# A change to a kernel

A Trainium2 kernel in raw Bass. Each change is traced through the code before it is run; then its result is given, and at the end why.

## The inputs

From the reference program:

~~~python
kernel_name = 'mk_flamingo_gated_d1_seqx_r4_f1fa02'
~~~

The reference program's inputs, by name, type and shape:

~~~text
x: float32 [4, 512, 512]
ctx_2048: float32 [4, 512, 512]
g_xattn: float32 [1]
g_ffn: float32 [1]
L0_xattn_ln_w: float32 [512]
L0_xattn_ln_b: float32 [512]
L0_xattn_wq: float32 [2048, 512]
L0_xattn_wq_scale: float32 []
L0_xattn_q_in_scale: float32 [512]
L0_xattn_wqx: float32 [2048, 512]
L0_xattn_wqx_scale: float32 []
L0_xattn_qx_in_scale: float32 [512]
L0_xattn_wk: float32 [1024, 512]
L0_xattn_wk_scale: float32 []
L0_xattn_k_in_scale: float32 [512]
L0_xattn_wv: float32 [1024, 512]
L0_xattn_wv_scale: float32 []
L0_xattn_v_in_scale: float32 [512]
L0_xattn_w_kv_x: float32 [2048, 512]
L0_xattn_qln_w: float32 [128]
L0_xattn_qln_b: float32 [128]
L0_xattn_kln_w: float32 [128]
L0_xattn_kln_b: float32 [128]
L0_xattn_qxln_w: float32 [128]
L0_xattn_qxln_b: float32 [128]
L0_xattn_kxln_w: float32 [128]
L0_xattn_kxln_b: float32 [128]
L0_xattn_wproj: float32 [512, 4096]
L0_xattn_proj_w_scale: float32 []
L0_xattn_proj_in_scale: float32 []
L0_xattn_proj_smooth: float32 [4096]
L0_ffn_w_gate_up: float32 [4096, 512]
L0_ffn_w_down: float32 [512, 2048]
~~~

## The kernel

This version passes the check below. Parts that the changes do not touch are left out, as marked.

~~~python
from contextlib import ExitStack
import concourse.bass as bass
from concourse import mybir
ALU = mybir.AluOpType
ACT = mybir.ActivationFunctionType
AX = mybir.AxisListType.X
F32 = mybir.dt.float32
F16 = mybir.dt.float16
BF16 = mybir.dt.bfloat16
U16 = mybir.dt.uint16
RMAX = bass.bass_isa.ReduceOp.max
EPS = 1e-5
MAGIC = 12582912.0
NB, S, DM, D, NG = 4, 512, 512, 128, 8
NT = NB * 4
NIT = NB * NG
SLOTS = 16
NSLOT = NIT * SLOTS
NHC = NIT * 4
VSCALE = 2.0 ** -14
PSCALE = 2.0 ** 11
HEAD_VEC = [0, 0, 1, 1, 2, 3]
HEAD_ORDER = [0, 4, 1, 5, 2, 3]
RATIO_OF = [0, 0, 1, 1, 2, 3]
FIRST, PAST = -26, NSLOT + 20
PVLAG = 9
PVS = ((0,), (1, 2), (3,), ())
GEMM_AT = 9
TILES = ((0, 0), (0, 1), (1, 0), (1, 1), (2, 0), (2, 1), (3, 0), (3, 1))
HEADS_AT = (10, 12, 14, 16, 18, 22)
FACTORS_AT = 6
TILE_LOAD = (-8, -4, -3, -1, -13, -12)
RAMP_LOAD = (-27, -26, -25, -20, -20, -19)
W0_AT = -22
PREP = {"mean": 2, "near": 3, "far": 4, "hi": 5, "lo": 6}
KV_AT = {"spread": 3, "whole": 4, "fac": 5}
KV_PREP = {"part": 2, "mid": 6, "hi": 7, "lo": 8}
STORE_W = 10
POOL_HI = 2
ACT_NORM = 2 * 4
WG_AT, CAT_AT, X2_AT = (448, 490), (474, 498), 507
RAMP = -4
OUT_AT = {"clip": 17, "field": 18, "step": 19, "add": 20, "sub": (21, 23), "store": 26}
JOBS_FROM = 92
SCALE_AT = {"sum": 218, "whole": 228, "fac": 229}
FLAG_AT = {"sum": 366, "whole": 372, "fac": 373}
X_AT = {
    "load": (1, 2, 3, 4),
    "stats": (6, 8, 9, 10),
    "rstd": (10,),
    "norm": (13, 14, 15, 16),
    "turn": (19, 24, 35, 51),
    "ctx": (62, 63, 64, 65),
    "quant": tuple(28 + k * 19 // 10 for k in range(40)),
    "bound": (70, 72, 74, 76),
    "cxp": (82,),
    "cxs": (83,),
    "cxw": (84,),
    "cxf": (85,),
    "mid": (90, 92, 94, 96),
    "parts": (104, 104, 104, 104),
}
EARLY = (0, 8, 16, 24, 31)
SPLIT = (23, 29)
COLS = [(0, 256, 0), (256, 512, 1), (512, 640, 2), (640, 768, 3)]
def tiles_at(n, step=0):
    it, j = divmod(n - GEMM_AT + 2 * SLOTS, SLOTS)
    return [(it, *TILES[j // 2])] if j % 2 == step and 0 <= it < NIT else []
def heads_at(n):
    out = []
    for o in range(6):
        it, j = divmod(n - HEADS_AT[o] + SLOTS, SLOTS)
        if j == 0 and 0 <= it < NIT:
            out.append((it, o))
    return out
def place_of(it, t):
    return it * 6 + (t if it < 2 else (t + 2) % 6)
def load_slot(it, t):
    return RAMP_LOAD[t] if it == 1 else (it - 2) * SLOTS + TILE_LOAD[t]
def tiles_of(n, after):
    return [(it, t) for it in range(1, NG) for t in (4, 5, 0, 1, 2, 3) if load_slot(it, t) == n - after]
def prep_at(n, what):
    return [(it, t) for it, t in tiles_of(n, PREP[what]) if t < 4]
def kv_prep_at(n, what):
    return [(it, t) for it, t in tiles_of(n, KV_PREP[what]) if t >= 4]
def kv_at(n, what):
    return [it for it in range(1, NG) if n == load_slot(it, 4) + KV_AT[what]]
def x_steps(n, what):
    b, at = divmod(n, NG * SLOTS)
    if not 0 <= b < NB - 1:
        return []
    return [(b + 1, t) for t, when in enumerate(X_AT[what]) if when == at]
def out_at(n):
    hc, t = divmod(n - PVLAG, 4)
    return [hc] if 0 <= hc < NHC and t == 2 else []
def pairs_at(n, when):
    pair, j = divmod(n - when, 8)
    return [pair] if j == 0 and 0 <= pair < NHC // 2 else []
def stored(pairs, i):
    return 16 * ((pairs - i + 2) // 3)
SUMS = [("sum", "wgu", j, j) for j in range(32)] + [("sum", "wd", j, 32 + j) for j in range(16)]
SPLITS = [("split", "wp", j, j) for j in range(32)]
TERNS = [("tern", "wgu", j, j) for j in range(32)] + [("tern", "wd", j, 32 + j) for j in range(16)]
JOBS = SUMS + SPLITS[:8] + [("scale", None, 0, 0)] + TERNS[:20]
JOBS += [t for i in range(4) for t in SPLITS[8 + 6 * i:14 + 6 * i] + TERNS[20 + i:21 + i]] + TERNS[24:]
JOB_SPANS = ((92, 231, 56), (232, 233, 1), (236, 288, 20), (288, 362, 28), (362, 442, 24))
K0 = 6 * NG
LAST_SPLIT = max(m for m, job in enumerate(JOBS) if job[0] == "split")
LAST_SUM = max(m for m, job in enumerate(JOBS) if job[0] == "sum")
def job_slots():
    at, m = {}, 0
    for first, last, count in JOB_SPANS:
        at.update({first + k * (last - first) // count: m + k for k in range(count)})
        m += count
    at[JOBS_FROM - 4] = -1
    return at
JOB_AT = job_slots()
def job_tables():
    value, before = {}, {}
    count = {}
    store, summed = {}, {}
    def up(name, m):
        count[name] = count.get(name, 0) + (16 if name.startswith(("l_st", "raw")) else 1)
        value[name, m] = count[name]
# ... lines 125 to 128 left out
        before[m] = (store.get(i), summed.get(i))
# ... lines 130 to 143 left out
JV, JB = job_tables()
def wait_b_n(q, tiles):
    q.wait_ge("b_n", min(tiles, ACT_NORM))
    q.wait_ge("b_na", tiles - ACT_NORM)
# ... lines 148 to 170 left out
BANK, OLDER, RAMP_LAST = ring_tables()
def xy_value(b, kt, v):
    return v * 4 + kt + 1 if b == 0 else 16 * b + 4 * kt + v + 1
def xq_value(b, v):
    return v + 1 if b == 0 else 4 + 8 * (b - 1) + 4 + v + 1
class Queue:
    def __init__(self, engine, name, sems):
        self.e, self.name, self.sems = engine, name, sems
        self.passed, self.links = {}, 0
    def wait_ge(self, sem, value):
        if value > self.passed.get(sem, 0):
            self.passed[sem] = value
            self.e.wait_ge(self.sems[sem], value)
    def done(self, instruction):
        self.links += 1
        instruction.then_inc(self.sems[self.name], 1)
        self.e.wait_ge(self.sems[self.name], self.links)
SEMS = (
    "const x_ld ctx_ld w_ld0 w_ld1 raw_ld0 raw_ld1 raw_ld2 w_st0 w_st1 cat_st0 cat_st1 cat_st2 l_st0 l_st1 "
    "wg_ld wd_ld wpl_ld cat_ld0 cat_ld1 x2_ld0 x2_ld1 o_st0 o_st1 "
    "pre_v pre_p pre_a pre_h pre_r pre_f pre_w const_ready x_mv x_rs x_n x_tr xy x_w x_q "
    "cx_pt cxp cxs cxw cxf cx_md cx_hi cx_lo wxp wxs wxw wxf wx_pt wm wc w_hi w_dn gf "
    "ga gb vh vx_lo a_st b_st a_rs b_rs a_n b_n b_na hd_tr y32 hd_hi hd_lo "
    "scores mx exp rc sc hi lo tr0 tr1 tr2 tr3 pv o_y o_c o_w o_q "
    "l_sum l_r l_ar l_sc l_t1 l_t2 l_hi l_lo l_ab l_fr l_fa flag "
    "id_b pj x1 f_mv f_rs h1b h1_tr h1t gu sl hh hx h2m hq m3 h2_tr hqt dn fin "
    "pe_own dve_own act_own pool_own sp_own"
).split()
def flamingo(nc, x, ctx, w4, wkv, lnp, insc, hln, smooth, scal, wp, wgu, wd, ident, out):
    ws = nc.dram_tensor("ws", (NG, 128, 8192), F16, kind="Internal").ap()
    catd = nc.dram_tensor("catd", (NB, 128, 32, S), F16, kind="Internal").ap()
    wpld = nc.dram_tensor("wpld", (128, 32, 512), F16, kind="Internal").ap()
    wgt = nc.dram_tensor("wgt", (128, 32, 512), BF16, kind="Internal").ap()
    wdt = nc.dram_tensor("wdt", (128, 16, 512), BF16, kind="Internal").ap()
    with ExitStack() as top:
        psum = top.enter_context(nc.psum_tensor("psum", [128, 8, 512], F32))
        def sbt(stack, name, shape, dt):
            return stack.enter_context(nc.sbuf_tensor(name, shape, dt))
        c = lambda name, shape, dt=F32: sbt(top, name, shape, dt)
        idf = c("idf", [128, 128])
# ... lines 211 to 213 left out
        ratio = c("ratio", [128, 4, 6])
# ... lines 215 to 221 left out
        wmean, magic = c("wmean", [128, 3, 5]), c("magic", [128, 1])
# ... lines 223 to 230 left out
        raw = [c(f"raw{i}", [128, 768]) for i in range(3)]
# ... lines 232 to 278 left out
        SB = lambda n: psum[:, n % 4, :]
        OB = psum[:, 4, :]
        PJ = lambda T: psum[:, 2 if T == 1 else 0, :]
        TR = psum[:, 1, :].bitcast(BF16)
        DN = psum[:, 2, :]
        AB = [(psum[:, 3, :], psum[:, 4, :]), (psum[:, 5, :], psum[:, 6, :])]
        TR2 = psum[:, 7, :].bitcast(BF16)
        WBANK = lambda it: psum[:, BANK["W", it] if it else 4, 0:128]
        CBANK = lambda b: psum[:, BANK["C", b] if b else 4, 128:256]
        XBANK = lambda b, kt: psum[:, BANK["X", 4 * b + kt], :] if b > 0 else psum[:, kt, :]
        def out_place(hc):
            it, s = divmod(hc, 4)
            b, g = divmod(it, NG)
            return it, s, b, s // 2 * 16 + g * 2 + s % 2
        def pt_part(n):
            return pt[n // 4 % 2][:].rearrange("p u t s -> p (u t) s")[:, :, n % 4 * 128:(n % 4 + 1) * 128]
        s = {name: top.enter_context(nc.semaphore("s_" + name)) for name in SEMS}
        def attention_over(q):
            wait_b_n(q, NIT * 4)
            for name, value in (("pv", NHC), ("o_q", NHC), ("lo", NSLOT), ("hi", NSLOT), ("exp", NSLOT),
                                ("vx_lo", NIT * 4), ("hd_lo", NIT * 6), ("a_n", NIT * 4),
                                ("x_q", xq_value(NB - 1, 3)),
                                ("tr0", NSLOT * 4), ("tr1", NSLOT * 4), ("tr2", NSLOT * 4), ("tr3", NSLOT * 4),
                                ("cat_st0", stored(NHC // 2, 0)), ("cat_st1", stored(NHC // 2, 1)),
                                ("cat_st2", stored(NHC // 2, 2))):
                q.wait_ge(name, value)
        def weights_over(q):
            q.wait_ge("gb", NIT * 4)
            q.wait_ge("cx_lo", NB * 4)
            q.wait_ge("l_ab", JV["l_ab", LAST_SPLIT])
            for m in (len(JOBS) - 2, len(JOBS) - 1):
                q.wait_ge(f"l_st{(K0 + m) % 2}", JV[f"l_st{(K0 + m) % 2}", m])
        def sp_program(handle):
            q = Queue(handle, "sp_own", s)
            e = q.e
            def load_x(b, t):
                q.wait_ge("cx_lo", 4 * b)
                e.dma_start(xt[:, t, :], x[b * S + t * 128:b * S + (t + 1) * 128, :]).then_inc(s["x_ld"], 16)
            def load_ctx(b, kt):
                q.wait_ge("x_tr", 4 * b + 4)
                e.dma_start(xt[:, kt, :], ctx[b][:, kt, :]).then_inc(s["ctx_ld"], 16)
            def load_raw(it, t):
                k = place_of(it, t)
                q.wait_ge("w_dn", k - 2)
                src = wkv[it][:, (t - 4) * 512:(t - 3) * 512] if t >= 4 else w4[it][:, t * 768:(t + 1) * 768]
                e.dma_start(raw[k % 3][:, 0:src.shape[1]], src).then_inc(s[f"raw_ld{k % 3}"], 16)
            def store_w(it, k):
                cols = slice(k * 1024, (k + 1) * 1024)
                q.wait_ge("w_dn", it * 6 + 6)
                e.dma_start(ws[it][:, cols], wbt[:, it % 2, cols]).then_inc(s[f"w_st{it % 2}"], 16)
            def load_w(it, k):
                cols = slice(k * 1024, (k + 1) * 1024)
                q.wait_ge("gb", (it - 1) * 4)
                q.wait_ge(f"w_st{it % 2}", 128 * (NG // 2))
                e.dma_start(wbt[:, it % 2, cols], ws[it % NG][:, cols]).then_inc(s[f"w_ld{it % 2}"], 16)
            def turn(n):
                q.wait_ge("hi", n + 1)
                q.wait_ge("lo", n + 1)
                q.wait_ge("pv", n // 4 - 1)
                e.dma_start_transpose(pt_part(n), pp[n % 4][:].rearrange("p u t -> p (u t)")).then_inc(s[f"tr{n % 4}"], 16)
            def load_job(m):
# ... lines 340 to 343 left out
                if m < 2:
                    q.wait_ge("w_dn", K0)
                elif JOBS[m - 2][0] == "sum":
                    q.wait_ge("l_sum", JV["l_sum", m - 2])
                elif JOBS[m - 2][0] == "tern":
                    q.wait_ge("l_t2", JV["l_t2", m - 2])
                elif JOBS[m - 2][0] == "split":
                    q.wait_ge("l_ab", JV["l_ab", m - 2])
                e.dma_start(raw[k % 2][:, 0:512], late_src[src][:, j, :]).then_inc(s[f"raw_ld{k % 2}"], 16)
            def store_job(m):
                what, src, j, _ = JOBS[m]
                i = (K0 + m) % 2
                if what == "tern":
                    q.wait_ge("l_t2", JV["l_t2", m])
                    dst = wgt if src == "wgu" else wdt
                    e.dma_start(dst[:, j, :], raw[i][:, 512:768].bitcast(BF16)).then_inc(s[f"l_st{i}"], 16)
                elif what == "split":
                    q.wait_ge("l_lo", JV["l_lo", m])
                    e.dma_start(wpld[:, j], raw[i][:, 512:768].bitcast(F16)).then_inc(s[f"l_st{i}"], 16)
            def load_cat(u):
                b, h = divmod(u, 2)
                if u >= 2:
                    q.wait_ge("pj", 2 * (u - 2) + 2)
                for i in range(3):
                    q.wait_ge(f"cat_st{i}", stored((b + 1) * NG * 2, i))
                e.dma_start(cat[u % 2][:], catd[b][:, :, h * 256:(h + 1) * 256]).then_inc(s[f"cat_ld{u % 2}"], 16)
            def load_cat_part(u, k):
                q.wait_ge("gb", (NIT - 1 + u) * 4)
                for i in range(3):
                    q.wait_ge(f"cat_st{i}", stored(NG * 2, i))
                e.dma_start(cat[u][:, 4 * k:4 * k + 4, :], catd[0][:, 4 * k:4 * k + 4, u * 256:(u + 1) * 256]).then_inc(
                    s[f"cat_ld{u}"], 16)
            def load_x2(T):
                q.wait_ge("x1", T - 1)
                e.dma_start(xr2[T % 2], x[T * 128:(T + 1) * 128, :]).then_inc(s[f"x2_ld{T % 2}"], 16)
            def load_wg(c):
                q.wait_ge("gb", (NIT - NG * (c < 8)) * 4)
                for m in (len(JOBS) - 2, len(JOBS) - 1):
                    q.wait_ge(f"l_st{(K0 + m) % 2}", JV[f"l_st{(K0 + m) % 2}", m])
                e.dma_start(wgs[:, c // 4, c % 4 * 1024:(c % 4 + 1) * 1024].rearrange("p (c n) -> p c n", c=2),
                            wgt[:, 2 * c:2 * c + 2, :]).then_inc(s["wg_ld"], 16)
# ... lines 385 to 448 left out
        def pe_program(handle):
            q = Queue(handle, "pe_own", s)
            e = q.e
            def read(kind, i):
# ... lines 453 to 463 left out
                elif kind == "W":
                    q.wait_ge("wxf", i + 1)
                elif kind == "C":
                    q.wait_ge("cxf", i + 1)
                else:
                    q.wait_ge("l_sc" if kind == "S" else "flag", 1)
            def free_bank(use):
                if use in OLDER:
                    read(*OLDER[use])
            def w_whole(it):
                if it:
                    free_bank(("W", it))
                else:
                    q.wait_ge("cxf", 1)
                q.wait_ge("wxs", it + 1)
                e.matmul(WBANK(it), ones[:], spread[:], start=True, stop=True).then_inc(s["wxw"], 1)
            def c_whole(b):
                if b:
                    free_bank(("C", b))
                q.wait_ge("cxs", b + 1)
                e.matmul(CBANK(b), ones[:], spread[:], start=True, stop=True).then_inc(s["cxw"], 1)
            def scale_whole():
                free_bank(("S", 0))
                q.wait_ge("l_r", 1)
                e.matmul(psum[:, BANK["S", 0], 0:2], ones[:], wsc[:, 0:2], start=True, stop=True).then_inc(s["l_ar"], 1)
            def flag_whole():
                free_bank(("F", 0))
                q.wait_ge("l_fr", 1)
                e.matmul(psum[:, BANK["F", 0], 0:1], ones[:], lsum[:, 32:33], start=True,
                         stop=True).then_inc(s["l_fa"], 1)
            def x_turn(b, kt):
                bank = XBANK(b, kt)
                if b > 0:
                    free_bank(("X", 4 * b + kt))
                q.wait_ge("const", 96)
                for t in range(4):
                    q.wait_ge("x_n", 4 * b + t + 1)
                    ins = e.transpose(bank[:, t * 128:(t + 1) * 128], xt[:, t, kt * 128:(kt + 1) * 128], idf[:])
                ins.then_inc(s["x_tr"], 1)
            def gemm(it, tt, part):
                b, i, n = it // NG, it % 2, it * 4 + tt
                xv = xq[b % 2][:].bitcast(F16)
                if part == 0:
                    free_bank(("A", n))
                    if tt == 0:
                        if b == 0:
                            q.wait_ge("w_dn", it * 6 + (6 if it > 1 else 4))
                        else:
                            q.wait_ge(f"w_ld{i}", 128 * ((it - NG) // 2 + 1))
# ... lines 513 to 516 left out
                if part == 3 and tt == 0:
                    q.wait_ge("cx_lo", 4 * b + 4)
                    if b == 0:
                        q.wait_ge("w_dn", it * 6 + 6)
                bank = psum[:, BANK["A" if part < 2 else "B", n], :]
                ts = slice(tt * 128, (tt + 1) * 128)
# ... lines 523 to 537 left out
            def head(it, o):
                j, n = HEAD_ORDER[o], it * 6 + o
                free_bank(("T", n))
                bank = psum[:, BANK["T", n], :]
                if j < 4:
                    q.wait_ge("a_n", it * 4 + 4)
                else:
                    wait_b_n(q, it * 4 + 4)
                for tt in range(4):
                    ins = e.transpose(bank[:, tt * 128:(tt + 1) * 128], xh[it % 2][:, tt, j, :], idf[:])
                ins.then_inc(s["hd_tr"], 1)
            def scores(n):
                it, sl_ = divmod(n, SLOTS)
                att, h, st = sl_ // 8, sl_ // 4 % 2, sl_ % 4
                i, jq, jk = it % 2, att * 2 + h, 4 + att
                q.wait_ge("hd_lo", it * 6 + max(HEAD_ORDER.index(jq), HEAD_ORDER.index(jk)) + 1)
                q.wait_ge("lo", n - 3)
                if n < 4:
                    read(*RAMP_LAST[n])
                ss = slice(st * 128, (st + 1) * 128)
                for k, (u, w) in enumerate(((0, 0), (0, 1), (1, 0))):
                    ins = e.matmul(SB(n), qk[i][:, jq, u, ss], qk[i][:, jk, w, :], start=k == 0, stop=k == 2)
                ins.then_inc(s["scores"], 1)
            def pv(hc, t):
                it, att = hc // 4, hc % 4 // 2
                if t == 0:
                    for k in range(4):
                        q.wait_ge(f"tr{k}", 16 * (hc + 1))
                    q.wait_ge("vx_lo", it * 4 + 4)
                    q.wait_ge("o_y", hc)
                src, v = pt[hc % 2], vv[it % 3]
                for k, (u, w) in enumerate(((0, 0), (0, 1), (1, 0))):
                    ins = e.matmul(OB, v[:, t, u, att, :], src[:, w, t, :], start=t == 0 and k == 0, stop=t == 3 and k == 2)
                if t == 3:
                    ins.then_inc(s["pv"], 1)
# ... lines 573 to 593 left out
            def turn_h1(T):
                q.wait_ge("id_b", 1)
                q.wait_ge("h1b", T + 1)
                q.wait_ge("h1t", T)
                for kt in range(4):
                    ins = e.transpose(TR[:, kt * 128:(kt + 1) * 128], h1b[:, kt * 128:(kt + 1) * 128], idb[:])
                ins.then_inc(s["h1_tr"], 1)
            def gate_up(T, k):
                n = T * 4 + k
                pa, pu = AB[n % 2]
                q.wait_ge("h1t", T + 1)
                q.wait_ge("wg_ld", 256)
                q.wait_ge("hh", n - 1)
                for dst, c0 in ((pa, k * 512), (pu, 2048 + k * 512)):
                    for kt in range(4):
                        ins = e.matmul(dst, h1t[T % 2][:, kt, :], wgs[:, kt, c0:c0 + 512], start=kt == 0, stop=kt == 3)
                ins.then_inc(s["gu"], 1)
            def turn_h2(T, half_):
                n = T * 2 + half_
                q.wait_ge("hq", n + 1)
                q.wait_ge("hqt", n)
                for k in range(8):
                    c0 = half_ * 1024 + k * 128
                    ins = e.transpose(TR2[:, k * 128:(k + 1) * 128], hq[:, c0:c0 + 128], idb[:])
                ins.then_inc(s["h2_tr"], 1)
            def down(T):
                q.wait_ge("hqt", T * 2 + 2)
                q.wait_ge("wd_ld", 16)
                q.wait_ge("fin", T)
                q.wait_ge("x1", 2)
                for k in range(16):
                    ins = e.matmul(DN, hqt[T % 2][:, k, :], wds[:, k, :], start=k == 0, stop=k == 15)
                ins.then_inc(s["dn"], 1)
# ... lines 627 to 629 left out
            for n in range(FIRST, PAST):
# ... lines 631 to 645 left out
                for b, _ in x_steps(n, "cxw"):
# ... lines 647 to 652 left out
                if 0 <= k < len(EARLY) - 1:
                    q.wait_ge("lo", NSLOT)
                    project(0, EARLY[k], EARLY[k + 1])
            for T in range(NT + 2):
# ... lines 657 to 687 left out
        def dve_program(handle):
            q = Queue(handle, "dve_own", s)
            e = q.e
            def factor(bank, whole, fac, kind, n):
                q.wait_ge(kind + "w", n + 1)
                q.done(e.tensor_reduce(whole, bank, AX, ALU.max))
                q.done(e.tensor_scalar(whole, whole, 1e-30, None, ALU.max))
                q.done(e.reciprocal(fac, whole))
                e.tensor_scalar(fac, fac, 1024.0, None, ALU.mult).then_inc(s[kind + "f"], 1)
            def ctx_part(b, kt):
                q.wait_ge("ctx_ld", 64 * (b + 1))
                q.wait_ge("cxp", b)
                e.tensor_reduce(cpt[:, kt:kt + 1], xt[:, kt, :], AX, ALU.max,
                                apply_absolute_value=True).then_inc(s["cx_pt"], 1)
            def ctx_max(b):
                q.wait_ge("cx_pt", 4 * b + 4)
                e.tensor_reduce(cmx[:, b, 0:1], cpt[:], AX, ALU.max, apply_absolute_value=True).then_inc(s["cxp"], 1)
            def ctx_factor(b):
                factor(CBANK(b), cmx[:, b, 1:2], cfa[:, b:b + 1], "cx", b)
            def ctx_lo(b, kt):
                q.wait_ge("cx_hi", 4 * b + kt + 1)
                e.tensor_tensor(ctxh[:, 1, kt, :], xt[:, kt, :], ctxh[:, 0, kt, :], ALU.subtract).then_inc(s["cx_lo"], 1)
            def head_sums(it, t):
                k = place_of(it, t)
                r, h = raw[k % 3], 2 if t >= 4 else 5
                src = r[:, 0:512].rearrange("p (k n) -> p k n", k=2)[:, :, 0:128] if t >= 4 else \
                    r[:, 0:640].rearrange("p (k n) -> p k n", k=5)
                q.wait_ge(f"raw_ld{k % 3}", JV[f"raw_ld{k % 3}", k])
                q.wait_ge("wc", k - 2)
                return e.tensor_reduce(wmean[:, k % 3, 0:h], src, AX, ALU.add)
            def head_means(it, t):
                k = place_of(it, t)
                q.done(head_sums(it, t))
                e.scalar_tensor_tensor(wmean[:, k % 3, :], wmean[:, k % 3, :], -1.0 / D, ratio[:, t, 0:5],
                                       ALU.mult, ALU.mult).then_inc(s["wm"], 1)
            def kv_part(it, t):
                head_sums(it, t).then_inc(s["wx_pt"], 1)
                last = e.tensor_reduce(wmx[:, it, t - 2:t - 1], raw[place_of(it, t) % 3][:, 0:512], AX, ALU.max,
                                       apply_absolute_value=True)
                if t == 5:
                    q.done(last)
                    e.tensor_tensor(wmx[:, it, 0:1], wmx[:, it, 2:3], wmx[:, it, 3:4], ALU.max).then_inc(s["wxp"], 1)
            def kv_factor(it):
                k = place_of(it, 4) % 3
                factor(WBANK(it), wmx[:, it, 1:2], wfa[:, it:it + 1], "wx", it)
                q.wait_ge("wxf", it + 1)
                q.wait_ge("wx_pt", 2 * it + 2)
                e.tensor_scalar(wmean[:, k:k + 2, 0:2], wmean[:, k:k + 2, 0:2], -1.0 / D, wfa[:, it:it + 1],
                                ALU.mult, ALU.mult).then_inc(s["wm"], 2)
            def x_stats(b, t):
                if t == 0:
                    q.wait_ge("x_ld", 64 * (b + 1))
                q.wait_ge("x_rs", b)
                q.done(e.bn_stats(xst[:, t, :], xt[:, t, :]))
                e.bn_aggr(xmv[:, t, :], xst[:, t, :]).then_inc(s["x_mv"], 1)
            def x_norm(b, t):
                q.wait_ge("x_rs", b + 1)
                e.tensor_scalar(xt[:, t, :], xt[:, t, :], xmv[:, t, 0:1], xr[:, t, 3:4],
                                ALU.subtract, ALU.mult).then_inc(s["x_n"], 1)
            def to_e4m3(src, tmp, dst):
                q.done(e.tensor_scalar(src, src, 448.0, -448.0, ALU.min, ALU.max))
                q.done(e.tensor_scalar(tmp.bitcast(U16), src.bitcast(U16), 0x7F80, None, ALU.bitwise_and))
                q.done(e.tensor_scalar(tmp, tmp, 24.0, 0.375, ALU.mult, ALU.max))
                q.done(e.tensor_tensor(src, src, tmp, ALU.add))
                return e.tensor_tensor(dst, src, tmp, ALU.subtract)
            def x_quant(b, k):
# ... lines 754 to 767 left out
                elif step == 3:
                    e.tensor_tensor(src, src, tmp, ALU.add).then_inc(done, 1)
                else:
                    e.tensor_tensor(src.bitcast(F16), src, tmp, ALU.subtract).then_inc(s["x_q"], 1)
            def x_quant_first(v):
                q.wait_ge("xy", xy_value(0, 3, v))
                src = xq[0][:, v, :]
                tmp = pt[0][:, 0].rearrange("p t s -> p (t s)").bitcast(BF16)
                to_e4m3(src, tmp, src.bitcast(F16)).then_inc(s["x_q"], 1)
            def v_lo(it, tt):
                n, ix = it * 4 + tt, it % 3
                bank = psum[:, BANK["B", n], :]
                q.wait_ge("vh", n + 1)
                e.scalar_tensor_tensor(vv[ix][:, tt, 1], bank.rearrange("p (a b) -> p a b", a=2)[:, :, 128:256], VSCALE,
                                       vv[ix][:, tt, 0], ALU.mult, ALU.subtract).then_inc(s["vx_lo"], 1)
            def stats_a(it, tt):
                n = it * 4 + tt
                q.wait_ge("ga", n + 1)
                q.wait_ge("a_rs", n - 1)
                bank = psum[:, BANK["A", n], :].rearrange("p (a h i) -> p a i h", a=2, h=2)
                e.bn_stats(ast[n % 2][:, 0, :], bank[:, 0])
                e.bn_stats(ast[n % 2][:, 1, :], bank[:, 1]).then_inc(s["a_st"], 1)
            def stats_b(it, tt):
                n = it * 4 + tt
                q.wait_ge("gb", n + 1)
                q.wait_ge("b_rs", n - 1)
                bank = psum[:, BANK["B", n], :].rearrange("p (h i) -> p i h", h=2)
                e.bn_stats(bst[n % 2][:], bank[:, 0:128, :]).then_inc(s["b_st"], 1)
            def norm_a(it, tt):
                n = it * 4 + tt
                q.wait_ge("a_rs", n + 1)
                q.wait_ge("hd_tr", (it - 1) * 6)
                e.tensor_tensor(xh[it % 2][:, tt, 0:4, :], psum[:, BANK["A", n], :].rearrange("p (h i) -> p h i", h=4),
                                ars[n % 2][:, 1, :].unsqueeze(2).broadcast_to([128, 4, 128]),
                                ALU.mult).then_inc(s["a_n"], 1)
            def norm_b(it, tt):
                n = it * 4 + tt
                q.wait_ge("vh", n + 1)
                q.wait_ge("b_rs", n + 1)
                q.wait_ge("hd_tr", (it - 1) * 6)
                e.tensor_tensor(xh[it % 2][:, tt, 4:6, :],
                                psum[:, BANK["B", n], :].rearrange("p (h i) -> p h i", h=2)[:, :, 0:128],
                                brs[n % 2][:, 1, :].unsqueeze(2).broadcast_to([128, 2, 128]),
                                ALU.mult).then_inc(s["b_n"], 1)
            def row_max(n):
                q.wait_ge("scores", n + 1)
                q.wait_ge("exp", n - 7)
                e.tensor_reduce(nmx[:, n % 8:n % 8 + 1], SB(n), AX, ALU.max, negate=True).then_inc(s["mx"], 1)
            def recip(n):
                k = slice(n % 8, n % 8 + 1)
                q.wait_ge("exp", n + 1)
                e.reciprocal(psm[:, k], psm[:, k]).then_inc(s["rc"], 1)
            def lo(n):
                k = n % 4
                q.wait_ge("hi", n + 1)
                e.scalar_tensor_tensor(pp[k][:, 1, :], SB(n), prs[:, n % 8:n % 8 + 1], pp[k][:, 0, :],
                                       ALU.mult, ALU.subtract).then_inc(s["lo"], 1)
            def out_step(pair, step):
                y, tmp = cy[pair % 3][:], cc[:]
                q.wait_ge("o_c", pair + 1)
                q.wait_ge("o_w", 3 * pair + step)
                if step == 0:
                    q.wait_ge("o_q", 2 * pair)
                    ins = e.tensor_scalar(tmp.bitcast(U16), y.bitcast(U16), 0x7F80, None, ALU.bitwise_and)
                elif step == 1:
                    ins = e.tensor_scalar(tmp, tmp, 24.0, 0.375, ALU.mult, ALU.max)
                else:
                    ins = e.tensor_tensor(y, y, tmp, ALU.add)
                ins.then_inc(s["o_w"], 1)
# ... lines 837 to 849 left out
            def weight_sums():
                q.wait_ge("l_sum", JV["l_sum", LAST_SUM])
                q.done(e.tensor_reduce(wsc[:, 0:1], wsum[:, 0:32], AX, ALU.add))
                e.tensor_reduce(wsc[:, 1:2], wsum[:, 32:48], AX, ALU.add).then_inc(s["l_r"], 1)
            def weight_scales():
                q.wait_ge("l_ar", 1)
                for k, size in ((4, 4096 * 512), (5, 2048 * 512)):
                    q.done(e.tensor_scalar(wsc[:, k:k + 1], psum[:, BANK["S", 0], k - 4:k - 3], 1.0 / size, EPS, ALU.mult, ALU.max))
                e.reciprocal(wsc[:, 6:8], wsc[:, 4:6]).then_inc(s["l_sc"], 1)
            def low_sum():
                q.wait_ge("l_ab", JV["l_ab", LAST_SPLIT])
                e.tensor_reduce(lsum[:, 32:33], lsum[:, 0:32], AX, ALU.add).then_inc(s["l_fr"], 1)
            def low_flag():
                q.wait_ge("l_fa", 1)
                e.tensor_scalar(flag[:], psum[:, BANK["F", 0], 0:1], 0.0, None, ALU.not_equal).then_inc(s["flag"], 1)
            def residual(T):
# ... lines 866 to 868 left out
                q.wait_ge("fin", T - 2)
                e.scalar_tensor_tensor(xx[:], PJ(T), cproj[:], xr2[T % 2], ALU.mult, ALU.add).then_inc(s["x1"], 1)
                q.wait_ge("x1", T + 1)
                q.done(e.bn_stats(fst[:], xx[:]))
# ... lines 873 to 896 left out
            def quant_h(T):
# ... lines 898 to 904 left out
                for half_ in range(2):
                    part = slice(half_ * 1024, (half_ + 1) * 1024)
                    e.tensor_scalar(hh[:, part], hh[:, part], m[:, 1:2], MAGIC, ALU.mult, ALU.add).then_inc(s["h2m"], 1)
                for half_ in range(2):
                    part = slice(half_ * 1024, (half_ + 1) * 1024)
# ... lines 910 to 913 left out
            def finish(T):
                q.wait_ge("dn", T + 1)
                q.wait_ge("m3", T + 1)
                q.wait_ge(f"o_st{T % 2}", 16 * (T // 2))
                e.scalar_tensor_tensor(fo[T % 2][:], DN, am2[T % 3][:, 3:4], x1[T % 3][:],
                                       ALU.mult, ALU.add).then_inc(s["fin"], 1)
            q.wait_ge("const", 96)
            e.memset(mhalf[:], -0.5)
# ... lines 922 to 978 left out
            def norms(n):
                for it, tt, half in tiles_at(n):
                    if half == 0:
                        norm_a(it, tt)
                    elif it * 4 + tt < ACT_NORM:
                        norm_b(it, tt)
                        v_lo(it, tt)
                    else:
                        v_lo(it, tt)
            def stats(n):
                for it, tt, half in tiles_at(n):
                    if half == 0:
                        stats_a(it, tt)
                    else:
                        stats_b(it, tt)
            for n in range(FIRST, PAST):
                if 0 <= n - 1 < NSLOT:
                    recip(n - 1)
                if 0 <= n < NSLOT:
                    row_max(n)
                if 0 <= n - 2 < NSLOT:
                    lo(n - 2)
                for tiles, at in ((stats, n - 1), (norms, n - 2)) if n < RAMP else ((norms, n - 2), (stats, n - 1)):
                    tiles(at)
                for k, step in enumerate(("field", "step", "add")):
                    for pair in pairs_at(n, OUT_AT[step]):
                        out_step(pair, k)
                for it, kt in prep_at(n, "mean"):
                    head_means(it, kt)
                for it, t in kv_prep_at(n, "part"):
                    kv_part(it, t)
                for it in kv_at(n, "fac"):
                    kv_factor(it)
                for b, t in x_steps(n, "stats"):
                    x_stats(b, t)
                for b, t in x_steps(n, "norm"):
                    x_norm(b, t)
                for b, k in x_steps(n, "quant"):
                    x_quant(b, k)
                for b, kt in x_steps(n, "bound"):
                    ctx_part(b, kt)
                for b, _ in x_steps(n, "cxp"):
                    ctx_max(b)
                for b, _ in x_steps(n, "cxf"):
                    ctx_factor(b)
                for b, kt in x_steps(n - 1, "parts"):
                    if kt >= 2:
                        ctx_lo(b, kt)
# ... lines 1027 to 1054 left out
        def act_program(handle):
            q = Queue(handle, "act_own", s)
            e = q.e
            def x_turned(b, kt, v):
                q.wait_ge("x_tr", 4 * b + kt + 1)
                q.wait_ge("const_ready", 1)
                if b >= 2 and kt == 0:
                    q.wait_ge("gb", (b - 1) * NG * 4)
                e.activation(xq[b % 2][:, v, kt * 512:(kt + 1) * 512], XBANK(b, kt), ACT.Identity,
                             bias=ybi[:, v, kt:kt + 1], scale=ysc[:, v, kt:kt + 1]).then_inc(s["xy"], 1)
            def w_mid(it, kt, first, last):
                k = place_of(it, kt)
                q.wait_ge("wm", k + 1)
                for h in range(first, last):
                    cols = raw[k % 3][:, h * 128:(h + 1) * 128]
                    if h < 5:
                        ins = e.activation(cols, cols, ACT.Identity, bias=wmean[:, k % 3, h:h + 1], scale=ratio[:, kt, h:h + 1])
                    else:
                        ins = e.activation(cols, cols, ACT.Copy, scale=ratio[:, kt, h:h + 1])
                if last == 6:
                    ins.then_inc(s["wc"], 1)
            def w_hi(it, kt):
                k, i = place_of(it, kt), it % 2
                q.wait_ge("wc", k + 1)
                q.wait_ge("gb", (it - 1) * 4)
                q.wait_ge(f"w_st{i}", 128 * (it // 2))
                e.activation(wb[i][:, 0, kt, :], raw[k % 3][:], ACT.Copy).then_inc(s["w_hi"], 1)
            def kv_mid(it, t):
                k = place_of(it, t)
                q.wait_ge("wm", k + 1)
                r = raw[k % 3][:, 0:512].rearrange("p (k n) -> p k n", k=2)
                for kt in range(2):
                    e.activation(r[:, kt, 0:128], r[:, kt, 0:128], ACT.Identity, bias=wmean[:, k % 3, kt:kt + 1],
                                 scale=wfa[:, it:it + 1])
                e.activation(r[:, :, 128:256], r[:, :, 128:256], ACT.Copy, scale=wfa[:, it:it + 1]).then_inc(s["wc"], 1)
            def kv_hi(it, t):
                k, i = place_of(it, t), it % 2
                q.wait_ge("wc", k + 1)
                q.wait_ge("gb", (it - 1) * 4)
                q.wait_ge(f"w_st{i}", 128 * (it // 2))
                e.activation(wkvb[i][:, 0, 2 * t - 8:2 * t - 6], raw[k % 3][:, 0:512].rearrange("p (k n) -> p k n", k=2),
                             ACT.Copy).then_inc(s["w_hi"], 1)
            def ctx_mid(b, kt):
                q.wait_ge("cxf", b + 1)
                e.activation(xt[:, kt, :], xt[:, kt, :], ACT.Copy, scale=cfa[:, b:b + 1]).then_inc(s["cx_md"], 1)
            def ctx_hi(b, kt):
                q.wait_ge("cx_md", 4 * b + kt + 1)
                q.wait_ge("gb", b * NG * 4)
                e.activation(ctxh[:, 0, kt, :], xt[:, kt, :], ACT.Copy).then_inc(s["cx_hi"], 1)
            def v_hi(it, tt):
                n, ix = it * 4 + tt, it % 3
                bank = psum[:, BANK["B", n], :]
                q.wait_ge("b_st", n + 1)
                q.wait_ge("pv", 4 * (it - 3) + 4)
                e.activation(vv[ix][:, tt, 0], bank.rearrange("p (a b) -> p a b", a=2)[:, :, 128:256], ACT.Copy,
                             scale=VSCALE).then_inc(s["vh"], 1)
            def norm_b(it, tt):
                n = it * 4 + tt
                q.wait_ge("vx_lo", n + 1)
                q.wait_ge("b_rs", n + 1)
                q.wait_ge("hd_tr", (it - 1) * 6)
                bank = psum[:, BANK["B", n], :]
                e.activation(xh[it % 2][:, tt, 4, :], bank[:, 0:128], ACT.Copy, scale=brs[n % 2][:, 1, 0:1])
                e.activation(xh[it % 2][:, tt, 5, :], bank[:, 256:384], ACT.Copy,
                             scale=brs[n % 2][:, 1, 1:2]).then_inc(s["b_na"], 1)
            def head_y(it, o):
                n = it * 6 + o
                vec = HEAD_VEC[HEAD_ORDER[o]]
                q.wait_ge("hd_tr", n + 1)
                q.wait_ge("hd_lo", n - 1)
                e.activation(y32[n % 2][:], psum[:, BANK["T", n], :], ACT.Identity, bias=hb[:, vec:vec + 1],
                             scale=hw[:, vec:vec + 1]).then_inc(s["y32"], 1)
            def exps(n):
                k = slice(n % 8, n % 8 + 1)
                q.wait_ge("mx", n + 1)
                q.wait_ge("sc", n - 7)
                e.activation(SB(n), SB(n), ACT.Exp, bias=nmx[:, k], accum_out=psm[:, k]).then_inc(s["exp"], 1)
            def scale(n):
                k = slice(n % 8, n % 8 + 1)
                q.wait_ge("rc", n + 1)
                q.wait_ge("lo", n - 7)
                e.activation(prs[:, k], psm[:, k], ACT.Copy, scale=PSCALE).then_inc(s["sc"], 1)
            def hi(n):
                q.wait_ge("sc", n + 1)
                q.wait_ge(f"tr{n % 4}", 16 * (n // 4))
                e.activation(pp[n % 4][:, 0, :], SB(n), ACT.Copy, scale=prs[:, n % 8:n % 8 + 1]).then_inc(s["hi"], 1)
            def o_out(hc):
                it, k, _, ft = out_place(hc)
                q.wait_ge("pv", hc + 1)
                q.wait_ge(f"cat_st{hc // 2 % 3}", 16 * (hc // 6))
                f = kfac[it % 4][:, k:k + 1] if k >= 2 else aco[:, ft:ft + 1]
                q.wait_ge("gf", it + 1)
                e.activation(cy[hc // 2 % 3][:, hc % 2 * 512:(hc % 2 + 1) * 512], OB, ACT.Copy,
                             scale=f).then_inc(s["o_y"], 1)
            def job_hi(m):
                j, i = JOBS[m][2], (K0 + m) % 2
                q.wait_ge(f"raw_ld{i}", JV[f"raw_ld{i}", K0 + m])
                e.activation(wps[:, j, :], raw[i][:, 0:512], ACT.Copy).then_inc(s["l_hi"], 1)
            def job(m):
                what, src, j, col = JOBS[m]
# ... lines 1155 to 1192 left out
            for n in range(FIRST, PAST):
# ... lines 1194 to 1197 left out
                if 0 <= n - 1 < NSLOT:
                    hi(n - 1)
                for hc in out_at(n):
                    o_out(hc)
                for it, tt, half in tiles_at(n - 1):
                    if half == 1:
                        v_hi(it, tt)
                for it, tt, half in tiles_at(n - 2):
                    if half == 1 and it * 4 + tt >= ACT_NORM:
                        norm_b(it, tt)
                for it, o in heads_at(n):
                    head_y(it, o)
                for b, kt in x_steps(n, "turn"):
                    x_turned(b, kt, 0)
                    x_turned(b, kt, 1)
                for b, kt in x_steps(n - 1, "turn"):
                    x_turned(b, kt, 2)
                    x_turned(b, kt, 3)
                for it, kt in prep_at(n, "near"):
                    w_mid(it, kt, 0, 3)
                for it, kt in prep_at(n, "far"):
                    w_mid(it, kt, 3, 6)
                for it, kt in prep_at(n, "hi"):
                    if it < POOL_HI:
                        w_hi(it, kt)
                for it, t in kv_prep_at(n, "mid"):
                    kv_mid(it, t)
                for it, t in kv_prep_at(n, "hi"):
                    if it < POOL_HI:
                        kv_hi(it, t)
                for b, kt in x_steps(n, "mid"):
                    ctx_mid(b, kt)
                for b, kt in x_steps(n, "parts"):
                    ctx_hi(b, kt)
                if JOB_AT.get(n, -1) >= 0 and JOBS[JOB_AT[n]][0] == "split":
                    job_hi(JOB_AT[n])
                for at in (n, n - 2):
                    m = JOB_AT.get(at, -1)
# ... lines 1236 to 1238 left out
            def copy_h1(T):
                q.wait_ge("h1_tr", T + 1)
                q.wait_ge("gu", (T - 2) * 4 + 4)
                e.activation(h1t[T % 2][:].rearrange("p k t -> p (k t)"), TR[:, 0:512], ACT.Copy).then_inc(s["h1t"], 1)
            def silu(T, k):
                n = T * 4 + k
                q.wait_ge("gu", n + 1)
                q.wait_ge("hh", n - 1)
                e.activation(sl[n % 2][:], AB[n % 2][0], ACT.Silu, scale=am[T % 3][:, 2:3]).then_inc(s["sl"], 1)
            def copy_h2(T, half_):
                n = T * 2 + half_
                q.wait_ge("h2_tr", n + 1)
                if n == 0:
                    attention_over(q)
                q.wait_ge("dn", T - 1)
                e.activation(hqt[T % 2][:, half_ * 8:(half_ + 1) * 8, :].rearrange("p k t -> p (k t)"), TR2,
                             ACT.Copy).then_inc(s["hqt"], 1)
# ... lines 1256 to 1268 left out
        def pool_program(handle):
            q = Queue(handle, "pool_own", s)
            e = q.e
            def w_spread(it):
                q.wait_ge("wxp", it + 1)
                q.wait_ge("wxw", it)
                q.wait_ge("cxw", 1)
                e.tensor_scalar(spread[:], idf[:], wmx[:, it, 0:1], 1.0, ALU.mult, ALU.mult).then_inc(s["wxs"], 1)
            def c_spread(b):
                q.wait_ge("cxp", b + 1)
                q.wait_ge("cxw", b)
                if b:
                    q.wait_ge("wxw", NG)
                e.tensor_scalar(spread[:], idf[:], cmx[:, b, 0:1], 1.0, ALU.mult, ALU.mult).then_inc(s["cxs"], 1)
            def group_factors(it):
                b, g = divmod(it, NG)
                f = kfac[it % 4]
                q.wait_ge("cxf", b + 1)
                q.wait_ge("wxf", g + 1)
                q.wait_ge("o_y", (it - 3) * 4)
                e.tensor_scalar(f[:, 0:1], cmx[:, b, 1:2], wmx[:, g, 1:2], 2.0 ** -20, ALU.mult, ALU.mult)
                q.done(e.tensor_scalar(f[:, 1:2], cfa[:, b:b + 1], wfa[:, g:g + 1], 1.0, ALU.mult, ALU.mult))
                e.tensor_scalar(eps6[it % 4][:, 5:6], f[:, 1:2], f[:, 1:2], EPS * D, ALU.mult, ALU.mult)
                e.tensor_scalar(f[:, 2:4], aco[:, 16 + 2 * g:18 + 2 * g], f[:, 0:1], 8.0,
                                ALU.mult, ALU.mult).then_inc(s["gf"], 1)
            def ctx_lo(b, kt):
                q.wait_ge("cx_hi", 4 * b + kt + 1)
                e.tensor_tensor(ctxh[:, 1, kt, :], xt[:, kt, :], ctxh[:, 0, kt, :], ALU.subtract).then_inc(s["cx_lo"], 1)
            def w_hi(it, kt):
                k, i = place_of(it, kt), it % 2
                q.wait_ge("wc", k + 1)
                q.wait_ge("gb", (it - 1) * 4)
                q.wait_ge(f"w_st{i}", 128 * (it // 2))
                e.tensor_scalar(wb[i][:, 0, kt, :], raw[k % 3][:], 1.0, 1.0, ALU.mult, ALU.mult).then_inc(s["w_hi"], 1)
            def kv_hi(it, t):
                k, i = place_of(it, t), it % 2
                q.wait_ge("wc", k + 1)
                q.wait_ge("gb", (it - 1) * 4)
                q.wait_ge(f"w_st{i}", 128 * (it // 2))
                e.tensor_scalar(wkvb[i][:, 0, 2 * t - 8:2 * t - 6], raw[k % 3][:, 0:512].rearrange("p (k n) -> p k n", k=2),
                                1.0, 1.0, ALU.mult, ALU.mult).then_inc(s["w_hi"], 1)
            def w_lo(it, kt):
                k, i = place_of(it, kt), it % 2
                q.wait_ge("w_hi", k + 1)
                e.tensor_tensor(wb[i][:, 1, kt, :], raw[k % 3][:], wb[i][:, 0, kt, :], ALU.subtract).then_inc(s["w_dn"], 1)
            def kv_lo(it, t):
                k, i, h = place_of(it, t), it % 2, slice(2 * t - 8, 2 * t - 6)
                q.wait_ge("w_hi", k + 1)
                e.tensor_tensor(wkvb[i][:, 1, h], raw[k % 3][:, 0:512].rearrange("p (k n) -> p k n", k=2),
                                wkvb[i][:, 0, h], ALU.subtract).then_inc(s["w_dn"], 1)
            def x_rstd(b):
                v, m = xmv[:, :, 1], mhalf[:, 0:4]
# ... lines 1321 to 1331 left out
            def rstd_a(it, tt):
                n = it * 4 + tt
                rs = ars[n % 2]
                q.wait_ge("a_st", n + 1)
                q.wait_ge("a_n", n - 1)
                q.wait_ge("gf", it + 1)
                q.done(e.tensor_tensor(rs[:, 0, :].rearrange("p (a h) -> p a h", h=2),
                                       ast[n % 2][:].rearrange("p a (h k) -> p a h k", k=3)[:, :, :, 2],
                                       eps6[it % 4][:, 0:4].rearrange("p (a h) -> p a h", h=2), ALU.add))
                e.tensor_tensor(rs[:, 1, :], rs[:, 0, :], mhalf[:, 0:4], ALU.pow).then_inc(s["a_rs"], 1)
            def rstd_b(it, tt):
                n = it * 4 + tt
                rs = brs[n % 2]
                q.wait_ge("b_st", n + 1)
                wait_b_n(q, n - 1)
                q.wait_ge("gf", it + 1)
                q.done(e.tensor_tensor(rs[:, 0, :], bst[n % 2][:].rearrange("p (h k) -> p h k", k=3)[:, :, 2],
                                       eps6[it % 4][:, 4:6], ALU.add))
                e.tensor_tensor(rs[:, 1, :], rs[:, 0, :], mhalf[:, 0:2], ALU.pow).then_inc(s["b_rs"], 1)
            def head_hi(it, o):
                j, n = HEAD_ORDER[o], it * 6 + o
                q.wait_ge("y32", n + 1)
                q.wait_ge("scores", (it - 1) * SLOTS)
                e.tensor_scalar(qk[it % 2][:, j, 0, :], y32[n % 2][:], 1.0, 1.0, ALU.mult,
                                ALU.mult).then_inc(s["hd_hi"], 1)
            def head_lo(it, o):
                j, n = HEAD_ORDER[o], it * 6 + o
                q.wait_ge("hd_hi", n + 1)
                e.tensor_tensor(qk[it % 2][:, j, 1, :], y32[n % 2][:], qk[it % 2][:, j, 0, :],
                                ALU.subtract).then_inc(s["hd_lo"], 1)
            def out_clip(pair):
                y = cy[pair % 3][:]
                q.wait_ge("o_y", 2 * pair + 2)
                e.tensor_scalar(y, y, 448.0, -448.0, ALU.min, ALU.max).then_inc(s["o_c"], 1)
            def out_sub(hc):
                half_ = slice(hc % 2 * 512, (hc % 2 + 1) * 512)
                y, tmp = cy[hc // 2 % 3][:, half_], cc[:, half_]
                q.wait_ge("o_w", hc // 2 * 3 + 3)
                e.tensor_tensor(y.bitcast(F16), y, tmp, ALU.subtract).then_inc(s["o_q"], 1)
            def job(m):
                what, _, j, _ = JOBS[m]
                i = (K0 + m) % 2
                f, o = raw[i][:, 0:512], raw[i][:, 512:768]
                if what == "split":
                    stored, summed = JB[m]
                    q.wait_ge("l_hi", JV["l_hi", m])
                    if stored is not None:
                        q.wait_ge(f"l_st{i}", JV[f"l_st{i}", stored])
                    if summed is not None:
                        q.wait_ge("l_ab", JV["l_ab", summed])
                    e.tensor_tensor(o.bitcast(F16)[:, 0:512], f, wps[:, j, :], ALU.subtract).then_inc(s["l_lo"], 1)
# ... lines 1383 to 1430 left out
                for b, _ in x_steps(n, "cxs"):
# ... lines 1432 to 1448 left out
def layout(i):
    import numpy as np
    get = lambda k: np.asarray(i[k])
    L = lambda k: get("L0_xattn_" + k)
# ... lines 1453 to 1479 left out
def kernel(**inputs):
    import concourse.bacc as _bacc
    from concourse.bass_utils import run_bass_kernel_spmd as _run
    arrays = {f"in_{k}": v for k, v in layout(inputs).items()}
    nc = _bacc.Bacc("TRN2", target_bir_lowering=False, num_devices=1, dynamic_dma_scratch_size=1024)
    args = [nc.dram_tensor(k, v.shape, mybir.dt.from_np(v.dtype), kind="ExternalInput").ap()
            for k, v in arrays.items()]
    out = nc.dram_tensor("out_0", (NB * S, DM), F32, kind="ExternalOutput").ap()
    flamingo(nc, *args, out)
    r = _run(nc, [arrays], core_ids=[0])
    return r.results[0]["out_0"].reshape(NB, S, DM)
~~~

## The check

Each version is built for the chip and then run in the instruction-level simulator with its race detector on. The run must end, and the outputs must be finite and agree with the reference within bounds. A version can fail by a data race, a semaphore race, a deadlock, NaN or inf, wrong values, a read of memory that it has not written, or a refusal by the build. The simulator fills memory that was never written with NaN and refuses most reads of bytes that still belong to an earlier tile.

## Change 1, to the kernel above

~~~diff
--- before.py
+++ after.py
@@ -30,14 +30,16 @@
 HEADS_AT = (10, 12, 14, 16, 18, 22)
 FACTORS_AT = 6
 TILE_LOAD = (-8, -4, -3, -1, -13, -12)
-RAMP_LOAD = (-27, -26, -25, -20, -20, -19)
+RAMP_LOAD = (-27, -26, -25, -16, -14, -13)
+FIRST_LOADS = {1: RAMP_LOAD, 2: (-4, 0, 1, 2, -8, -7), 3: (9, 12, 13, 15, 5, 6)}
 W0_AT = -22
-PREP = {"mean": 2, "near": 3, "far": 4, "hi": 5, "lo": 6}
+PREP = {"mean": 2, "centre": 3, "near": 3, "far": 4, "hi": 5, "lo": 6}
 KV_AT = {"spread": 3, "whole": 4, "fac": 5}
 KV_PREP = {"part": 2, "mid": 6, "hi": 7, "lo": 8}
 STORE_W = 10
 POOL_HI = 2
 ACT_NORM = 2 * 4
+DVE_MID = 2
 WG_AT, CAT_AT, X2_AT = (448, 490), (474, 498), 507
 RAMP = -4
 OUT_AT = {"clip": 17, "field": 18, "step": 19, "add": 20, "sub": (21, 23), "store": 26}
@@ -76,7 +78,7 @@
 def place_of(it, t):
     return it * 6 + (t if it < 2 else (t + 2) % 6)
 def load_slot(it, t):
-    return RAMP_LOAD[t] if it == 1 else (it - 2) * SLOTS + TILE_LOAD[t]
+    return FIRST_LOADS[it][t] if it in FIRST_LOADS else (it - 2) * SLOTS + TILE_LOAD[t]
 def tiles_of(n, after):
     return [(it, t) for it in range(1, NG) for t in (4, 5, 0, 1, 2, 3) if load_slot(it, t) == n - after]
 def prep_at(n, what):
@@ -189,7 +191,7 @@
     "const x_ld ctx_ld w_ld0 w_ld1 raw_ld0 raw_ld1 raw_ld2 w_st0 w_st1 cat_st0 cat_st1 cat_st2 l_st0 l_st1 "
     "wg_ld wd_ld wpl_ld cat_ld0 cat_ld1 x2_ld0 x2_ld1 o_st0 o_st1 "
     "pre_v pre_p pre_a pre_h pre_r pre_f pre_w const_ready x_mv x_rs x_n x_tr xy x_w x_q "
-    "cx_pt cxp cxs cxw cxf cx_md cx_hi cx_lo wxp wxs wxw wxf wx_pt wm wc w_hi w_dn gf "
+    "cx_pt cxp cxs cxw cxf cx_md cx_hi cx_lo wxp wxs wxw wxf wx_pt wm w_ce wc w_hi w_dn gf "
     "ga gb vh vx_lo a_st b_st a_rs b_rs a_n b_n b_na hd_tr y32 hd_hi hd_lo "
     "scores mx exp rc sc hi lo tr0 tr1 tr2 tr3 pv o_y o_c o_w o_q "
     "l_sum l_r l_ar l_sc l_t1 l_t2 l_hi l_lo l_ab l_fr l_fa flag "
@@ -720,6 +722,12 @@
                 q.done(head_sums(it, t))
                 e.scalar_tensor_tensor(wmean[:, k % 3, :], wmean[:, k % 3, :], -1.0 / D, ratio[:, t, 0:5],
                                        ALU.mult, ALU.mult).then_inc(s["wm"], 1)
+            def head_centre(it, t):
+                k = place_of(it, t)
+                q.wait_ge("wm", k + 1)
+                r = raw[k % 3][:, 0:256].rearrange("p (k n) -> p k n", k=2)
+                e.scalar_tensor_tensor(r, r, ratio[:, t, 0:1], wmean[:, k % 3, 0:2].unsqueeze(2).broadcast_to([128, 2, 128]),
+                                       ALU.mult, ALU.add).then_inc(s["w_ce"], 1)
             def kv_part(it, t):
                 head_sums(it, t).then_inc(s["wx_pt"], 1)
                 last = e.tensor_reduce(wmx[:, it, t - 2:t - 1], raw[place_of(it, t) % 3][:, 0:512], AX, ALU.max,
@@ -1005,6 +1013,9 @@
                         out_step(pair, k)
                 for it, kt in prep_at(n, "mean"):
                     head_means(it, kt)
+                for it, kt in prep_at(n, "centre"):
+                    if it >= DVE_MID:
+                        head_centre(it, kt)
                 for it, t in kv_prep_at(n, "part"):
                     kv_part(it, t)
                 for it in kv_at(n, "fac"):
@@ -1214,7 +1225,7 @@
                     x_turned(b, kt, 2)
                     x_turned(b, kt, 3)
                 for it, kt in prep_at(n, "near"):
-                    w_mid(it, kt, 0, 3)
+                    w_mid(it, kt, 2 if it >= DVE_MID else 0, 3)
                 for it, kt in prep_at(n, "far"):
                     w_mid(it, kt, 3, 6)
                 for it, kt in prep_at(n, "hi"):
@@ -1296,6 +1307,7 @@
                 e.tensor_tensor(ctxh[:, 1, kt, :], xt[:, kt, :], ctxh[:, 0, kt, :], ALU.subtract).then_inc(s["cx_lo"], 1)
             def w_hi(it, kt):
                 k, i = place_of(it, kt), it % 2
+                q.wait_ge("w_ce", (it - DVE_MID) * 4 + kt + 1)
                 q.wait_ge("wc", k + 1)
                 q.wait_ge("gb", (it - 1) * 4)
                 q.wait_ge(f"w_st{i}", 128 * (it // 2))
~~~

### Trace

1. The hunks in order.
 - Constants: it=1 loads t3, t4, t5 move from -20, -20, -19 to -16, -14, -13. `FIRST_LOADS` gives it=2 (-4, 0, 1, 2, -8, -7) and it=3 (9, 12, 13, 15, 5, 6). `PREP` gains "centre": 3, and `DVE_MID = 2` is new.
 - `load_slot` uses the table for it 1..3.
 - `SEMS` gains `w_ce`.
 - DVE gains `head_centre`, which touches `raw[k%3][:,0:256]`, `wmean` and `ratio`.
 - The DVE loop calls it after `head_means` for it>=2.
 - ACT `w_mid` near starts at h=2 for it>=2.
 - Pool `w_hi` waits on `w_ce`.

2. Do loads keep the order of `place_of`? For it=1, k=6..11 load at -27, -26, -25, -16, -14, -13. For it=2, k=12..17 (t4, t5, t0..t3) load at -8, -7, -4, 0, 1, 2. For it=3, k=18..23 load at 5, 6, 9, 12, 13, 15. For it=4, k=24 loads at 19. The sequence is strictly rising.

3. Do the count semaphores still rise in k?
 - `w_dn`: w tiles finish at load+6, kv tiles at load+8. k=9 is at -10, k=10 at -6, k=11 at -5, k=12 at 0, k=13 at 1, k=14 at 2, k=17 at 8, k=18 at 13, k=19 at 14, k=20 at 15. Ordered.
 - `w_hi`: k=13 at 0, k=14 at 1; k=19 at 13, k=20 at 14. Ordered.
 - `wc`: k=13 at -1, k=14 at 0; k=19 at 12, k=20 at 13. Ordered.
 - `wm`: `kv_factor(2)` at -3 adds two, giving 14, and `head_means` for k=14 is at -2. `kv_factor(3)` is at 10, k=20's mean at 11. `kv_factor(1)` is at -9, after k=9's mean at -14. Ordered.

4. Is `w_ce` counted right? Pool `w_hi` runs only for it>=2 under `POOL_HI = 2`, the same bound as `DVE_MID`. The wait is `(it - 2) * 4 + kt + 1`: it=2, kt=0 gives 1; it=3, kt=0 gives 5; it=7, kt=3 gives 24. DVE issues 24 centres in t0..t3 order, one increment each. The last count matches.

5. Does `head_centre` see finished inputs? It waits `wm >= k+1`, raised on completion by the `scalar_tensor_tensor` that writes `wmean`; that one follows `q.done(head_sums)`. A mean for k+1 may sit ahead in the same slot, but it uses another `k % 3`, and all `wm` increments come from DVE. The page on VectorE says its drain does not make a same-engine read-after-write safe; the semaphore wait supplies the order here.

6. Do ACT and DVE overlap in `raw`? ACT near now handles only h=2, columns 256:384; far handles 384:768. DVE writes 0:256 in place, with the same stride and no shift. ACT no longer writes 0:256 for these tiles, so the ranges are disjoint.

7. Who could overwrite or read too early? Pool `w_hi` reads all 768 columns after both `w_ce` and `wc`. `w_lo` follows `w_hi`, then `w_dn` frees the buffer for SP. Is DVE's own later write of `wmean[:, k%3]` ordered after the centre? `head_sums(k+3)` waits its `raw_ld`; that load waits `w_dn >= k+1`, which follows `w_hi` and so `w_ce`. Closed through the chain.

8. Same values? ACT computed `raw * ratio[h] + wmean[h]` for h=0,1. DVE uses `ratio[:, t, 0:1]` for both. `RATIO_OF = [0, 0, 1, 1, 2, 3]` and `COLS` (0, 256, 0) put both heads on one ratio; the construction of `ratio` is left out. Shapes are [128,2,128] F32 with a two-column mean broadcast. All operands start at partition 0 in SBUF, so the hang over different start quadrants cannot apply.

9. Do new load slots make SP wait on later work? k=13 at -7 needs k=10's `kv_lo` at Pool -6. k=18 at 5 needs k=15's at 6; k=19 at 6 needs 7; k=21 at 12 needs 13; k=22 at 13 needs 14. Each points one slot ahead. For k=18, the needed chain is mean at DVE 2, centre at 3, far at ACT 4, hi at Pool 5, lo at 6. ACT `hi(3)` at slot 4 needs no transpose beyond count 0. For k=21 the chain is `kv_mid` at ACT 11 behind `hi(10)`, which needs turn 6; `lo(6)` runs at DVE 8. That turn can be issued well before SP slot 12, though the turn's slot is in the omitted part of `sp_program`. No cycle shows.

10. Are consumers met? `gemm(1,0,0)` at -7 needs `w_dn` 10, reached at Pool -10. Its part 3 needs 12, reached at -5. `gemm(2)` at slot 9 needs 18, reached at 8. `gemm(3)` at 25 needs 24, reached at 21. `kv_factor(1)` at -9 needs spread at Pool -11 and whole at PE -10, and `wx_pt` 4 from -11. Met.

11. Does `group_factors(1)` come too early? It waits `wxf >= 2`, now from DVE slot -9 instead of -15. `FACTORS_AT = 6` suggests Pool slot -10, but the call is left out. DVE slot -9 first runs `norm_a(0,3)`, needing `a_rs` 4. If Pool's `rstd_a(0,3)` sat behind `group_factors(1)`, the queues would close a cycle. If it sat ahead, all drains. The printed lines do not settle the order; this stays open as the main deadlock risk.

12. Stores and banks: `store_w` waits `w_dn` 12 for it=1; its slot is left out. An anchor on t0 would give -17, ahead of load k=9 on SP; an anchor on t3 gives -6, after all loads. `BANK` and `OLDER` come from `ring_tables`, also left out. W moves to -10, -4 and 9 in the PE order.

13. Weighing: the new semaphore, operands and buffer reuse all close, and count orders hold for every checked transition. The riskiest new access is DVE's in-place write of `raw[:, 0:256]`, closed by `q.wait_ge("w_ce", ...)` in Pool `w_hi`. The residual doubt is a queue cycle in the ramp from the later it=1 kv tiles. The forecast is a pass, with deadlock the likeliest failure.

Verdict before the run: it passes the check (chance of passing: 69 in 100).

### Result

The version passed the check. It also gave the right result on a Trainium2 chip.

## Why change 1 passed

A near version deadlocked:

~~~text
DeadlockException: Deadlock detected!
simulate(): machine quiescent with 8 timeline(s) still parked — deadlock:
  Core 0: DVE waits for SP, SP waits for PL, PL waits for DVE.
  The program has branches, so an instruction said to be still to come may never run.
  Core 0: DVE is stuck at I-17050 (EventSemaphore, just before kernel.py:719): s_raw_ld0 (Sem105) is 96 and must be >= 112. SP I-123 (DMACopy, kernel.py:326) would add 16, but SP is stuck at it; 73 more instructions would add to it.
[cut]
~~~

From that version to this one:

~~~diff
--- before.py
+++ after.py
@@ -32,5 +32,5 @@
 TILE_LOAD = (-8, -4, -3, -1, -13, -12)
 RAMP_LOAD = (-27, -26, -25, -16, -14, -13)
-NEXT_LOAD = (-4, 0, 1, 2, -8, -7)
+FIRST_LOADS = {1: RAMP_LOAD, 2: (-4, 0, 1, 2, -8, -7), 3: (9, 12, 13, 15, 5, 6)}
 W0_AT = -22
 PREP = {"mean": 2, "centre": 3, "near": 3, "far": 4, "hi": 5, "lo": 6}
@@ -79,5 +79,5 @@
     return it * 6 + (t if it < 2 else (t + 2) % 6)
 def load_slot(it, t):
-    return (RAMP_LOAD, NEXT_LOAD)[it - 1][t] if it <= 2 else (it - 2) * SLOTS + TILE_LOAD[t]
+    return FIRST_LOADS[it][t] if it in FIRST_LOADS else (it - 2) * SLOTS + TILE_LOAD[t]
 def tiles_of(n, after):
     return [(it, t) for it in range(1, NG) for t in (4, 5, 0, 1, 2, 3) if load_slot(it, t) == n - after]
~~~

A load of tile k waits `q.wait_ge("w_dn", k - 2)`, so it needs tile k-3 finished on Pool, six slots after that tile's load (eight for kv tiles). Iteration 2 now loads t1 (k=15) and t2 (k=16) at 0 and 1, so Pool finishes them at 6 and 7.

The near version left iteration 3 on the formula: t4 and t5 (k=18, 19) at SP 3 and 4, and DVE's `kv_part` at 5 and 6. DVE 5 then needed SP 3, which needed Pool 6. The message fits: `s_raw_ld0` stands at 96, six loads of k%3 = 0 (0, 3, 6, 9, 12, 15), and DVE needs 112, the seventh, k=18. It also reports SP waiting for Pool and Pool for DVE. Pool's exact instruction is cut; likely it needs a DVE result queued behind `kv_part`, such as `stats_a(1,3)` at DVE 6.

`3: (9, 12, 13, 15, 5, 6)` puts the loads at 5 and 6 and DVE's first use at 7 and 8, each after the Pool slot it depends on (6 and 7). Pool can then draw on DVE's earlier slots. SP still waits one slot ahead, which the passing version tolerates. The rule comes from the code's waits and from the message: each queue stops at its first unmet wait.

The trace in hindsight. Step 9 decided it: k=18 at 5 needs Pool 6 and k=19 at 6 needs Pool 7, both recounted correctly. It stopped short of the deciding comparison, DVE's `kv_part` at 7 and 8 against those Pool slots, so "No cycle shows" was only partly grounded. Step 13 placed the doubt on "the later it=1 kv tiles"; the near version broke at iteration 3's first kv tile. Steps 11 and 12 rested on left-out call slots and `ring_tables`. The result settles step 11's feared cycle: none occurred in the simulator run, and the chip run gave the right result. It does not reveal where those calls stand.

To carry over. When load slots on a rotating buffer move, recount for the next iteration too: compare the slot where the consumer first waits for each load with the slot where another queue frees that buffer, and check what that queue needs from the consumer before then.
